# A change to a kernel

A Trainium2 kernel in raw Bass for eight cores. Each change is traced through the code before it is run; then its result is given, and at the end why.

## The inputs

From the reference program:

~~~python
kernel_name = 'mk_seq_preln_d1_jaxref_1024_02a35d'
def setup_inputs(seed: int = 0):
    np.random.seed(seed)
    _w = jnp.asarray
    def _L0_attn_setup():
        import jax, jax.numpy as jnp
        import numpy as np
        import math
        D_KEY = 64
        D_VALUE = 64
        NUM_HEADS = 16
        D_MODEL = D_VALUE * NUM_HEADS
        key = jax.random.key(seed)
        ks = jax.random.split(key, 5)
        B, N = (2, 2048)
        s = 1.0 / math.sqrt(D_MODEL)
        return {'x': jax.random.normal(ks[0], (B, N, D_MODEL), dtype=jnp.float32), 'Wq': jax.random.normal(ks[1], (D_MODEL, D_KEY * NUM_HEADS), dtype=jnp.float32) * s, 'Wk': jax.random.normal(ks[2], (D_MODEL, D_KEY * NUM_HEADS), dtype=jnp.float32) * s, 'Wv': jax.random.normal(ks[3], (D_MODEL, D_MODEL), dtype=jnp.float32) * s, 'Wp': jax.random.normal(ks[4], (D_MODEL, D_MODEL), dtype=jnp.float32) * s}
    _L0_attn_in = _L0_attn_setup()
    def _L0_ffn_setup():
        import jax, jax.numpy as jnp
        import numpy as np
        D_MODEL = 1024
        key = jax.random.key(seed)
        k_x, k_w, k_a1, k_a2 = jax.random.split(key, 4)
        x = jax.random.normal(k_x, (4, 2048, D_MODEL), dtype=jnp.float32)
        weight = jax.random.normal(k_w, (D_MODEL, D_MODEL), dtype=jnp.float32) * 0.02
        aux_weight1 = jax.random.normal(k_a1, (D_MODEL, D_MODEL), dtype=jnp.float32) * 0.02
        aux_weight2 = jax.random.normal(k_a2, (D_MODEL, D_MODEL), dtype=jnp.float32) * 0.02
        bias = jnp.zeros((D_MODEL,), dtype=jnp.float32)
        return {'x': x, 'weight': weight, 'aux_weight1': aux_weight1, 'aux_weight2': aux_weight2, 'bias': bias}
    _L0_ffn_in = _L0_ffn_setup()
    _d = {
        "L0_attn_x": _L0_attn_in["x"],
        "L0_attn_Wq": _L0_attn_in["Wq"],
        "L0_attn_Wk": _L0_attn_in["Wk"],
        "L0_attn_Wv": _L0_attn_in["Wv"],
        "L0_attn_Wp": _L0_attn_in["Wp"],
        "L0_ffn_weight": _L0_ffn_in["weight"],
        "L0_ffn_aux_weight1": _L0_ffn_in["aux_weight1"],
        "L0_ffn_aux_weight2": _L0_ffn_in["aux_weight2"],
        "L0_ffn_bias": _L0_ffn_in["bias"],
    }
    _x0 = _d["L0_attn_x"]
    _d["L0_attn_x"] = jax.random.normal(jax.random.fold_in(jax.random.key(seed), 1), (8, 2048, 1024), dtype=_x0.dtype)
    del _x0
    return _d
~~~

## The kernel

This version passes the check below. Lines that stand in the diff are not repeated here, as marked.

~~~python
import contextlib
from collections import deque
import numpy as np
import ml_dtypes
import concourse.bass as bass
import concourse.mybir as mybir
from concourse.bass_utils import run_bass_kernel_spmd
F32 = mybir.dt.float32
BF16 = mybir.dt.bfloat16
AF = mybir.ActivationFunctionType
ALU = mybir.AluOpType
AX = mybir.AxisListType
N = 2048
D = 1024
NT = N // 128
NK = D // 128
NP = 8
EPS = 1e-5
VW = 66
QC = 256
# ... lines 21 to 26 stand in the diff
NQT = QC // 128
NPV = (NQT + 1) // 2
NFILL = 8 - 2 * NSLOT - NPV
class Sem:
    def __init__(self, handle, step):
        self.h = handle
        self.step = step
        self.n = 0
    def inc(self, instr):
        instr.then_inc(self.h, self.step)
        self.n += self.step
        return (self, self.n)
def build_program():
    nc = bass.Bass("TRN2", target_bir_lowering=False)
    x_d = nc.dram_tensor("x", [N, D], F32, kind="ExternalInput").ap()
    wqkv_d = nc.dram_tensor("wqkv", [3, NP, 128, NK * 128], F32, kind="ExternalInput").ap()
    big_d = {}
    for wn in ("w1t", "w2", "w3", "wp"):
        big_d[wn] = nc.dram_tensor(wn, [128, NK * D], F32, kind="ExternalInput").ap()
    bias_d = nc.dram_tensor("bias", [1, D], F32, kind="ExternalInput").ap()
    identb_d = nc.dram_tensor("identb", [128, 128], BF16, kind="ExternalInput").ap()
    identf_d = nc.dram_tensor("identf", [128, 128], F32, kind="ExternalInput").ap()
    out_d = nc.dram_tensor("out", [N, D], F32, kind="ExternalOutput").ap()
    ctx = contextlib.ExitStack()
    E = ctx.enter_context
    with ctx:
        def sb(name, cols, dt):
            return E(nc.sbuf_tensor(name, [128, cols], dt))
        S = sb("S", NK * N, BF16)
        aoT = sb("aoT", NP * N, BF16)
        qT = [sb(f"qT{i}", N, BF16) for i in range(2)]
        kT = [sb(f"kT{i}", N, BF16) for i in range(2)]
        v = [sb(f"v{i}", NT * 2 * VW, BF16) for i in range(2)]
        P = [sb(f"P{i}", 1024, BF16) for i in range(NPB)]
        wsl = [[sb(f"w{n}{i}", NK * 128, BF16) for i in range(2)] for n in "qkv"]
        bufA = sb("bufA", NK * D, BF16)
# ... lines 63 to 71 stand in the diff
        sixteenth = sb("sixteenth", 128, F32)
        biasb = sb("biasb", D, F32)
        mhalf = sb("mhalf", 1, F32)
        st6 = [sb(f"st6_{i}", 12, F32) for i in range(4)]
        mv = sb("mv", 2 * NT, F32)
        ve = sb("ve", NT, F32)
# ... lines 78 to 83 stand in the diff
        nm2 = sb("nm2", NT, F32)
        gm = sb("gm", 2, F32)
        g2 = sb("g2", 1, F32)
        cb = [sb(f"cb{i}", 1, F32) for i in range(2)]
        rc = [sb(f"rc{i}", 2 * NQT, F32) for i in range(2)]
        S_k = S[:].rearrange("p (k n) -> p k n", k=NK)
        ao_k = aoT[:].rearrange("p (k n) -> p k n", k=NP)
        A_k = bufA[:].rearrange("p (k n) -> p k n", k=NK)
        B_k = bufB[:].rearrange("p (k n) -> p k n", k=NK)
        C_k = bufC[:].rearrange("p (k n) -> p k n", k=NK)
        wsl_k = [[w[:].rearrange("p (k n) -> p k n", k=NK) for w in ws] for ws in wsl]
        v_h = [t[:].rearrange("p (g c) -> p g c", c=VW) for t in v]
        aoT_f = aoT[:].bitcast(F32)
        bufC_f = bufC[:].bitcast(F32)
        x_tile = [aoT_f[:, D * t:D * (t + 1)] for t in range(8)]
        x_tile += [xs[:, D * t:D * (t + 1)] for t in range(6)]
        x_tile += [bufC_f[:, D * t:D * (t + 1)] for t in range(2)]
        S_f = S[:].bitcast(F32)
        xn2T = [S[:, 1024 * i:1024 * (i + 1)].rearrange("p (k n) -> p k n", k=NK) for i in range(3)]
        th = [S_f[:, 2048 + 1024 * i:2048 + 1024 * (i + 1)] for i in range(3)]
        sc = [E(nc.psum_tensor(f"sc{i}", [128, 1024], F32)) for i in range(NSLOT)]
        pv = [E(nc.psum_tensor(f"pv{i}", [128, 512], F32)) for i in range(NPV)]
        fl = [E(nc.psum_tensor(f"fl{i}", [128, 512], F32)) for i in range(NFILL)]
        bank = []
        for t in sc:
            bank += [t[:, 0:512], t[:, 512:1024]]
        PV0 = len(bank)
        bank += [t[:] for t in pv]
        FL0 = len(bank)
        bank += [t[:] for t in fl]
        bank_b = [b.bitcast(BF16) for b in bank]
        bank_free = [None] * 8
        TE, VE, SE, SP, GP = nc.tensor, nc.vector, nc.scalar, nc.sync, nc.gpsimd
        def esem(name):
            return Sem(E(nc.semaphore(name)), 1)
        def dsem(name):
# ... lines 120 to 125 stand in the diff
        d_B = [dsem(f"d_B{i}") for i in range(4)]
        d_C = [dsem(f"d_C{i}") for i in range(4)]
        d_o = [dsem(f"d_o{i}") for i in range(3)]
        waited = {}
        def need(eng, *tokens):
            for tok in tokens:
                if tok is None:
                    continue
                sem, n = tok
# ... lines 135 to 140 stand in the diff
        x_in = [(d_x[t], 16) for t in range(NT)]
        def load_slice(n, p):
            return d_w[n][p % 2].inc(GP.dma_start(wsl[n][p % 2][:], wqkv_d[n, p]))
# ... lines 144 to 154 stand in the diff
        for i in range(2):
            gp_ones = s_gp.inc(GP.memset(v[i][:], 1.0))
        def load_big(dst, sems, wn, after):
            need(GP, *after)
            got = []
            for i in range(4):
                got.append(sems[i].inc(GP.dma_start(dst[:, 2048 * i:2048 * (i + 1)],
                                                    big_d[wn][:, 2048 * i:2048 * (i + 1)])))
            return got
        ring = {"banks": list(range(8)), "i": 0}
        def next_bank():
            b = ring["banks"][ring["i"] % len(ring["banks"])]
            ring["i"] += 1
            need(TE, bank_free[b])
            return b
# ... lines 170 to 195 stand in the diff
            for j in range(4):
                t = 4 * g + j
                for k in range(NK):
# ... lines 199 to 239 stand in the diff
            for k in range(NK):
# ... lines 241 to 252 stand in the diff
            for k in range(NK):
# ... lines 254 to 265 stand in the diff
        iters = [(p, c, u) for p in range(NP) for c in range(NCQ) for u in range(NU)]
        def emit_qk(t):
# ... lines 268 to 274 stand in the diff
                for h in range(2):
                    ins = TE.matmul(sc[s][:, 512 * h + QC * i:512 * h + QC * (i + 1)],
                                    kT[p % 2][64 * h:64 * (h + 1), 128 * m:128 * (m + 1)],
                                    qT[p % 2][64 * h:64 * (h + 1), QC * c:QC * (c + 1)],
                                    start=True, stop=True, tile_position=(64 * h, 0),
                                    skip_group_check=True)
            qk_mm[t] = s_te.inc(ins)
            qk_done[p] = qk_mm[t]
        def emit_exp(t):
            p, c, u = iters[t]
            s = t % NSLOT
            need(SE, qk_mm[t], cb_in[p], pv_mm.get(t - NPB))
            exp_in[t] = s_se.inc(SE.activation(P[t % NPB][:], sc[s][:], AF.Exp,
                                               bias=cb[p % 2][:], scale=0.125))
            bank_free[2 * s] = bank_free[2 * s + 1] = exp_done[p] = exp_in[t]
        def emit_pv(t):
# ... lines 291 to 351 stand in the diff
            b = next_bank()
            need(TE, *fold["wp_in"], aoT_in[(NP - 1, (128 * t) // QC)])
# ... lines 354 to 359 stand in the diff
            wp_add[(t, fh)] = bank_free[b] = s_ve.inc(VE.tensor_add(xh, xh, bank[b]))
# ... lines 361 to 572 stand in the diff
    return nc
_NC_CACHE = {}
def _get_nc():
    if "nc" not in _NC_CACHE:
        _NC_CACHE["nc"] = build_program()
    return _NC_CACHE["nc"]
def _rows(w):
    w = np.asarray(w, dtype=np.float32)
    return np.ascontiguousarray(w.reshape(NK, 128, -1).transpose(1, 0, 2).reshape(128, -1))
def _slices(w):
    w = np.asarray(w, dtype=np.float32)
    return w.reshape(NK, 128, NP, 128).transpose(2, 1, 0, 3).reshape(NP, 128, NK * 128)
def kernel(L0_attn_x, L0_attn_Wq, L0_attn_Wk, L0_attn_Wv, L0_attn_Wp,
           L0_ffn_weight, L0_ffn_aux_weight1, L0_ffn_aux_weight2, L0_ffn_bias):
    x = np.ascontiguousarray(np.asarray(L0_attn_x, dtype=np.float32))
    shared = {
        "wqkv": np.ascontiguousarray(np.stack([_slices(L0_attn_Wq), _slices(L0_attn_Wk), _slices(L0_attn_Wv)])),
        "wp": _rows(L0_attn_Wp),
        "w1t": _rows(np.asarray(L0_ffn_weight, dtype=np.float32).T),
        "w2": _rows(L0_ffn_aux_weight1),
        "w3": _rows(L0_ffn_aux_weight2),
        "bias": np.ascontiguousarray(np.asarray(L0_ffn_bias, dtype=np.float32).reshape(1, D)),
        "identb": np.eye(128, dtype=ml_dtypes.bfloat16),
        "identf": np.eye(128, dtype=np.float32),
    }
    nc = _get_nc()
    in_maps = [{"x": np.ascontiguousarray(x[b]), **shared} for b in range(8)]
    res = run_bass_kernel_spmd(nc, in_maps, core_ids=list(range(8)))
    return np.stack([r["out"] for r in res.results], axis=0)
~~~

## The check

Each version is built for the chip and then run in the instruction-level simulator with its race detector on. The run must end, and the outputs must be finite and agree with the reference within bounds. A version can fail by a data race, a semaphore race, a deadlock, NaN or inf, wrong values, a read of memory that it has not written, or a refusal by the build. The simulator fills memory that was never written with NaN and refuses most reads of bytes that still belong to an earlier tile.

## Change 1, to the kernel above

~~~diff
--- before.py
+++ after.py
@@ -21,6 +21,7 @@
 NSLOT = 3
 BATCH = 2
 NPB = 4
+NXN = 4
 NCQ = N // QC
 MPI = 1024 // (2 * QC)
 NU = NT // MPI
@@ -63,9 +64,9 @@
         bufB = sb("bufB", NK * D, BF16)
         bufC = sb("bufC", NK * D, BF16)
         xs = sb("xs", 6 * D, F32)
-        xn = [sb(f"xn{i}", D, BF16) for i in range(3)]
+        xn = [sb(f"xn{i}", D, BF16) for i in range(NXN)]
         ao = [sb(f"ao{i}", QC, BF16) for i in range(2)]
-        sq = sb("sq", N, BF16)
+        sq = [sb(f"sq{i}", N, BF16) for i in range(2)]
         identb = sb("identb_sb", 128, BF16)
         identf = sb("identf_sb", 128, F32)
         onesb = sb("onesb", 1, BF16)
@@ -78,6 +79,7 @@
         rs = sb("rs", NT, F32)
         rs1 = sb("rs1", NT, F32)
         nm = sb("nm", NT, F32)
+        bm = sb("bm", NT, F32)
         mv2 = sb("mv2", 2 * NT, F32)
         ve2 = sb("ve2", NT, F32)
         rs2 = sb("rs2", NT, F32)
@@ -120,6 +122,7 @@
             return Sem(E(nc.semaphore(name)), 16)
         s_te, s_ve, s_se, s_gp = esem("s_te"), esem("s_ve"), esem("s_se"), esem("s_gp")
         d_c = dsem("d_c")
+        d_b = dsem("d_b")
         d_x = [dsem(f"d_x{t}") for t in range(NT)]
         d_w = [[dsem(f"d_w{n}{i}") for i in range(2)] for n in "qkv"]
         d_A = [dsem(f"d_A{i}") for i in range(4)]
@@ -135,6 +138,8 @@
                 if waited.get((eng, sem), 0) < n:
                     eng.wait_ge(sem.h, n)
                     waited[(eng, sem)] = n
+        d_c.inc(SP.dma_start(identb[:], identb_d))
+        const_in = d_c.inc(SP.dma_start(identf[:], identf_d))
         for t in range(NT):
             x_rows = x_d[128 * t:128 * (t + 1), :]
             d_x[t].inc(SP.dma_start(x_tile[t], x_rows))
@@ -144,11 +149,6 @@
         w_in = {}
         for n in (1, 0, 2):
             w_in[(n, 0)] = load_slice(n, 0)
-        GP.dma_start(identb[:], identb_d).then_inc(d_c.h, 16)
-        GP.dma_start(identf[:], identf_d).then_inc(d_c.h, 16)
-        GP.dma_start(biasb[:], bias_d.partition_broadcast(128)).then_inc(d_c.h, 16)
-        d_c.n = 48
-        const_in = (d_c, 48)
         GP.memset(mhalf[:], -0.5)
         GP.memset(sixteenth[:], -1.0 / 16.0)
         GP.memset(onesb[:], 1.0)
@@ -170,26 +170,45 @@
         S_in = [None] * 4
         k_in, q_in, v_in = {}, {}, {}
         proj_mm = {}
-        def unit_k(p, g):
-            b = next_bank()
-            need(TE, w_in[(1, p)], S_in[g])
+        sq_in = {}
+        g_mm = {}
+        def proj_mms(n, p, g, b):
+            need(TE, w_in[(n, p)], S_in[g])
             for k in range(NK):
-                ins = TE.matmul(bank[b], wsl_k[1][p % 2][:, k, :], S_k[:, k, 512 * g:512 * (g + 1)],
+                ins = TE.matmul(bank[b], wsl_k[n][p % 2][:, k, :], S_k[:, k, 512 * g:512 * (g + 1)],
                                 start=(k == 0), stop=(k == NK - 1))
-            mm = proj_mm[(1, p)] = s_te.inc(ins)
-            need(VE, mm, qk_done.get(p - 2), sq_done.get((1, p - 2)))
+                if k < NK - 1:
+                    yield 1
+            proj_mm[(n, p)] = s_te.inc(ins)
+        def square(n, src, p, g, got):
+            need(VE, got, g_mm.get((n, p - 1)))
+            cols = slice(512 * g, 512 * (g + 1))
+            sq_in[(n, p, g)] = s_ve.inc(VE.tensor_mul(sq[n][:, cols], src[p % 2][:, cols], src[p % 2][:, cols]))
+        def evict_k(p, g, b, mm):
+            need(VE, mm, qk_done.get(p - 2))
             k_in[(p, g)] = bank_free[b] = s_ve.inc(
                 VE.tensor_copy(kT[p % 2][:, 512 * g:512 * (g + 1)], bank[b]))
+            square(1, kT, p, g, k_in[(p, g)])
+        def evict_q(p, g, b, mm, eng=None):
+            if eng is SE:
+                need(SE, mm)
+                q_in[(p, g)] = bank_free[b] = s_se.inc(
+                    SE.copy(qT[p % 2][:, 512 * g:512 * (g + 1)], bank[b]))
+            else:
+                need(VE, mm, qk_done.get(p - 2))
+                q_in[(p, g)] = bank_free[b] = s_ve.inc(
+                    VE.tensor_copy(qT[p % 2][:, 512 * g:512 * (g + 1)], bank[b]))
+            square(0, qT, p, g, q_in[(p, g)])
+        def unit_k(p, g):
+            b = next_bank()
+            yield from proj_mms(1, p, g, b)
+            evict_k(p, g, b, proj_mm[(1, p)])
+            yield 1
         def unit_q(p, g):
             b = next_bank()
-            need(TE, w_in[(0, p)], S_in[g])
-            for k in range(NK):
-                ins = TE.matmul(bank[b], wsl_k[0][p % 2][:, k, :], S_k[:, k, 512 * g:512 * (g + 1)],
-                                start=(k == 0), stop=(k == NK - 1))
-            mm = proj_mm[(0, p)] = s_te.inc(ins)
-            need(VE, mm, qk_done.get(p - 2), sq_done.get((0, p - 2)))
-            q_in[(p, g)] = bank_free[b] = s_ve.inc(
-                VE.tensor_copy(qT[p % 2][:, 512 * g:512 * (g + 1)], bank[b]))
+            yield from proj_mms(0, p, g, b)
+            evict_q(p, g, b, proj_mm[(0, p)])
+            yield 1
         def unit_v(p, g):
             b = next_bank()
             need(TE, w_in[(2, p)], S_in[g])
@@ -199,41 +218,47 @@
                     ins = TE.matmul(bank[b][:, 128 * j:128 * (j + 1)], S_k[:, k, 128 * t:128 * (t + 1)],
                                     wsl_k[2][p % 2][:, k, :], start=(k == 0), stop=(k == NK - 1),
                                     skip_group_check=True)
+                    if (j, k) != (3, NK - 1):
+                        yield 0.25
             mm = proj_mm[(2, p)] = s_te.inc(ins)
             need(VE, mm, pv_done.get(p - 2), gp_ones)
             v_in[(p, g)] = bank_free[b] = s_ve.inc(VE.tensor_copy(
                 v_h[p % 2][:, 8 * g:8 * (g + 1), 0:64],
                 bank[b].rearrange("p (g c) -> p g c", c=64)))
-        sq_done = {}
-        g_mm = {}
-        def unit_g1(p):
-            b = next_bank()
-            for n, src, got in ((0, qT, q_in), (1, kT, k_in)):
-                need(VE, g_mm.get(n), *[got[(p, g)] for g in range(4)])
-                m = sq_done[(n, p)] = s_ve.inc(VE.tensor_mul(sq[:], src[p % 2][:], src[p % 2][:]))
-                need(TE, m)
+            yield 0.25
+        def run(unit):
+            for _ in unit:
+                pass
+        g_in = {}
+        cb_in = {}
+        def guard1(p, b):
+            for n in range(2):
+                need(TE, gp_ones, *[sq_in[(n, p, g)] for g in range(4)])
                 for t in range(NT):
-                    ins = TE.matmul(bank[b][:, NT * n + t:NT * n + t + 1], sq[:, 128 * t:128 * (t + 1)],
+                    ins = TE.matmul(bank[b][:, 256 + NT * n + t:256 + NT * n + t + 1],
+                                    sq[n][:, 128 * t:128 * (t + 1)],
                                     onesb[:], start=True, stop=True, skip_group_check=True)
-                g_mm[0] = g_mm[1] = s_te.inc(ins)
-            need(VE, g_mm[0], g_in.get("gm_read"))
-            g_in["gm"] = bank_free[b] = s_ve.inc(VE.tensor_reduce(
-                gm[:], bank[b][:, 0:2 * NT].rearrange("p (n t) -> p n t", n=2), AX.X, ALU.max))
-        g_in = {}
-        def unit_g2(p):
-            b = next_bank()
+                g_mm[(n, p)] = s_te.inc(ins)
+            def evict():
+                need(VE, g_mm[(1, p)], g_in.get("gm_read"))
+                g_in["gm"] = bank_free[b] = s_ve.inc(VE.tensor_reduce(
+                    gm[:], bank[b][:, 256:256 + 2 * NT].rearrange("p (n t) -> p n t", n=2), AX.X, ALU.max))
+            return evict
+        def guard2(p, b):
             need(TE, g_in["gm"], const_in)
-            mm = g_in["gm_read"] = s_te.inc(TE.transpose(bank[b][0:2, 0:128], gm[:], identf[:]))
-            need(VE, mm, g_in.get("g2_read"))
-            g_in["g2"] = bank_free[b] = s_ve.inc(VE.reduce_max(g2[0:2, :], bank[b][0:2, 0:128], axis=AX.X))
-        cb_in = {}
-        def unit_g3(p):
-            b = next_bank()
+            mm = g_in["gm_read"] = s_te.inc(TE.transpose(bank[b][0:2, 256:384], gm[:], identf[:]))
+            def evict():
+                need(VE, mm, g_in.get("g2_read"))
+                g_in["g2"] = bank_free[b] = s_ve.inc(VE.reduce_max(g2[0:2, :], bank[b][0:2, 256:384], axis=AX.X))
+            return evict
+        def guard3(p, b):
             need(TE, g_in["g2"], gp_ones)
-            mm = g_in["g2_read"] = s_te.inc(TE.matmul(bank[b][:, 0:1], sixteenth[0:2, :], g2[0:2, :],
+            mm = g_in["g2_read"] = s_te.inc(TE.matmul(bank[b][:, 256:257], sixteenth[0:2, :], g2[0:2, :],
                                                       start=True, stop=True))
-            need(VE, mm, exp_done.get(p - 2))
-            cb_in[p] = bank_free[b] = s_ve.inc(VE.tensor_copy(cb[p % 2][:], bank[b][:, 0:1]))
+            def evict():
+                need(VE, mm, exp_done.get(p - 2))
+                cb_in[p] = bank_free[b] = s_ve.inc(VE.tensor_copy(cb[p % 2][:], bank[b][:, 256:257]))
+            return evict
         fold = {"w12": [], "w123": {}}
         def unit_w12(e, ch):
             b = next_bank()
@@ -241,12 +266,15 @@
                 need(TE, A_in[k // 2], B_in[k // 2])
                 ins = TE.matmul(bank[b], B_k[:, k, 128 * e:128 * (e + 1)],
                                 A_k[:, k, 512 * ch:512 * (ch + 1)], start=(k == 0), stop=(k == NK - 1))
+                if k < NK - 1:
+                    yield 1
             fold["w12_mm"] = s_te.inc(ins)
             need(VE, fold["w12_mm"])
             fold["w12_in"] = bank_free[b] = s_ve.inc(
                 VE.tensor_copy(C_k[:, e, 512 * ch:512 * (ch + 1)], bank[b]))
-        def load_w3():
-            fold["w3_in"] = load_big(bufA, d_A, "w3", [fold["w12_mm"]])
+            if (e, ch) == (NK - 1, 1):
+                fold["w3_in"] = load_big(bufA, d_A, "w3", [fold["w12_mm"]])
+            yield 1
         def unit_w123(ct, fh):
             b = next_bank()
             need(TE, fold["w12_in"])
@@ -254,12 +282,15 @@
                 need(TE, fold["w3_in"][k // 2])
                 ins = TE.matmul(bank[b], C_k[:, k, 128 * ct:128 * (ct + 1)],
                                 A_k[:, k, 512 * fh:512 * (fh + 1)], start=(k == 0), stop=(k == NK - 1))
+                if k < NK - 1:
+                    yield 1
             fold["w123_mm"] = s_te.inc(ins)
             need(VE, fold["w123_mm"], fold["w12_mm"])
             fold["w123_in"] = bank_free[b] = s_ve.inc(
                 VE.tensor_copy(B_k[:, ct, 512 * fh:512 * (fh + 1)], bank[b]))
-        def load_wp():
-            fold["wp_in"] = load_big(bufC, d_C, "wp", [fold["w123_mm"]])
+            if (ct, fh) == (NK - 1, 1):
+                fold["wp_in"] = load_big(bufC, d_C, "wp", [fold["w123_mm"]])
+            yield 1
         qk_mm, exp_in, pv_mm = {}, {}, {}
         qk_done, exp_done, pv_done = {}, {}, {}
         norm_in, ao_mm, aoT_in = {}, {}, {}
@@ -268,7 +299,7 @@
             p, c, u = iters[t]
             s = t % NSLOT
             need(TE, bank_free[2 * s], bank_free[2 * s + 1])
-            need(TE, *[q_in[(p, g)] for g in range((QC * c) // 512, (QC * c + QC - 1) // 512 + 1)])
+            need(TE, q_in[(p, (QC * c) // 512)])
             for i in range(MPI):
                 m = MPI * u + i
                 need(TE, k_in[(p, m // 4)])
@@ -291,61 +322,63 @@
             p, c, u = iters[t]
             need(TE, exp_in[t])
             if u == 0:
-                need(TE, *[bank_free[PV0 + j] for j in range(NPV)])
+                need(TE, bank_free[PV0])
             for i in range(MPI):
                 m = MPI * u + i
                 need(TE, v_in[(p, m // 4)])
                 for qt in range(NQT):
                     for h in range(2):
-                        col = VW * ((qt % 2) * 2 + h)
+                        col = VW * (qt * 2 + h)
                         off = 512 * h + QC * i + 128 * qt
-                        ins = TE.matmul(bank[PV0 + qt // 2][:, col:col + 65],
+                        ins = TE.matmul(bank[PV0][:, col:col + 65],
                                         P[t % NPB][:, off:off + 128],
                                         v[p % 2][:, VW * (2 * m + h):VW * (2 * m + h) + 65],
-                                        start=(u == 0 and i == 0 and qt % 2 == 0 and h == 0),
+                                        start=(u == 0 and i == 0 and qt == 0 and h == 0),
                                         stop=(u == NU - 1 and i == MPI - 1), skip_group_check=True)
             pv_mm[t] = s_te.inc(ins)
             pv_done[p] = pv_mm[t]
         def emit_norm(p, c):
             i = (p * NCQ + c) % 2
+            nb = 2 * NQT
             need(VE, pv_done[p], norm_in.get((p * NCQ + c) - 2))
-            nb = min(NQT, 2) * 2
-            for j in range(NPV):
-                sums = bank[PV0 + j][:, 0:VW * nb].rearrange("p (g c) -> p g c", c=VW)
-                m = s_ve.inc(VE.reciprocal(rc[i][:, nb * j:nb * (j + 1)], sums[:, :, 64]))
+            sums = bank[PV0][:, 0:VW * nb].rearrange("p (g c) -> p g c", c=VW)
+            m = s_ve.inc(VE.reciprocal(rc[i][:], sums[:, :, 64]))
             need(VE, m, ao_mm.get((p * NCQ + c) - 2))
-            for j in range(NPV):
-                sums = bank[PV0 + j][:, 0:VW * nb].rearrange("p (g c) -> p g c", c=VW)
-                r = rc[i][:, nb * j:nb * (j + 1)].unsqueeze(2).to_broadcast([128, nb, 64])
-                m = s_ve.inc(VE.tensor_tensor(
-                    ao[i][:, 64 * nb * j:64 * nb * (j + 1)].rearrange("p (g c) -> p g c", c=64),
-                    sums[:, :, 0:64], r, ALU.mult))
-                bank_free[PV0 + j] = m
-            norm_in[p * NCQ + c] = m
-        def unit_ao(p, c):
+            norm_in[p * NCQ + c] = bank_free[PV0] = s_ve.inc(VE.tensor_tensor(
+                ao[i][:].rearrange("p (g c) -> p g c", c=64), sums[:, :, 0:64],
+                rc[i][:].unsqueeze(2).to_broadcast([128, nb, 64]), ALU.mult))
+        def turn_ao(p, c, b):
             i = (p * NCQ + c) % 2
-            b = next_bank()
             need(TE, norm_in[p * NCQ + c], const_in)
             for qt in range(NQT):
                 ins = TE.transpose(bank_b[b][:, 128 * qt:128 * (qt + 1)],
                                    ao[i][:, 128 * qt:128 * (qt + 1)], identb[:])
             ao_mm[p * NCQ + c] = s_te.inc(ins)
-            need(VE, ao_mm[p * NCQ + c])
-            aoT_in[(p, c)] = bank_free[b] = s_ve.inc(
-                VE.tensor_copy(ao_k[:, p, QC * c:QC * (c + 1)], bank_b[b][:, 0:QC]))
+            def evict():
+                need(VE, ao_mm[p * NCQ + c])
+                aoT_in[(p, c)] = bank_free[b] = s_ve.inc(
+                    VE.tensor_copy(ao_k[:, p, QC * c:QC * (c + 1)], bank_b[b][:, 0:QC]))
+            return evict
         xr = {}
         x1_in, add_done, x2_in, xn2_in, t2_mm, xn2T_in, ff_mm, tanh_in, th_in, out_in = ({} for _ in range(10))
         xn_read = {}
         wp_add = {}
+        stage = {"tail": False}
+        late = []
+        def scalar_soon(thunk):
+            if stage["tail"]:
+                thunk()
+            else:
+                late.append(thunk)
         def reload(t):
             need(SP, add_done.get(t - 6), xn_in[8 + t % 6])
             xr[t] = d_x[t].inc(SP.dma_start(xs[:, D * (t % 6):D * (t % 6 + 1)], x_d[128 * t:128 * (t + 1), :]))
         def x1_tile(t):
             return xs[:, D * (t % 6):D * (t % 6 + 1)]
         def emit_base(t):
-            need(GP, xr[t], rs1_in[t])
-            x1_in[t] = s_gp.inc(GP.tensor_scalar(x1_tile(t), x1_tile(t), rs1[:, t:t + 1], nm[:, t:t + 1],
-                                                 ALU.mult, ALU.add))
+            need(GP, xr[t], rs1_in)
+            x1_in[t] = s_gp.inc(GP.tensor_scalar(x1_tile(t), x1_tile(t), rs1[:, t:t + 1], bm[:, t:t + 1],
+                                                 ALU.mult, ALU.subtract))
         def unit_wp(t, fh):
             if fh == 0:
                 emit_base(t)
@@ -354,6 +387,8 @@
             for k in range(NK):
                 ins = TE.matmul(bank[b], ao_k[:, k, 128 * t:128 * (t + 1)],
                                 C_k[:, k, 512 * fh:512 * (fh + 1)], start=(k == 0), stop=(k == NK - 1))
+                if k < NK - 1:
+                    yield 1
             mm = s_te.inc(ins)
             need(VE, mm, x1_in[t])
             xh = x1_tile(t)[:, 512 * fh:512 * (fh + 1)]
@@ -361,212 +396,253 @@
             need(VE, wp_add[(t, fh)])
             st = st6[t % 4]
             m = s_ve.inc(VE.bn_stats(st[:, 6 * fh:6 * (fh + 1)], xh))
-            if fh == 0:
-                return
-            need(VE, m)
-            m = s_ve.inc(VE.bn_aggr(mv2[:, 2 * t:2 * t + 2], st[:]))
-            need(VE, m)
-            m = s_ve.inc(VE.tensor_scalar(ve2[:, t:t + 1], mv2[:, 2 * t + 1:2 * t + 2], EPS, None, ALU.add))
-            need(GP, m, gp_ones)
-            m = s_gp.inc(GP.tensor_tensor(rs2[:, t:t + 1], ve2[:, t:t + 1], mhalf[:], ALU.pow))
-            need(VE, m)
-            m = s_ve.inc(VE.tensor_scalar(nm2[:, t:t + 1], mv2[:, 2 * t:2 * t + 1], rs2[:, t:t + 1], -1.0,
-                                          ALU.mult, ALU.mult))
-            need(SE, m, xn_read.get(t - 3))
-            xn2_in[t] = s_se.inc(SE.activation(xn[t % 3][:], x1_tile(t), AF.Identity,
-                                               bias=nm2[:, t:t + 1], scale=rs2[:, t:t + 1]))
+            if fh == 1:
+                need(VE, m)
+                m = s_ve.inc(VE.bn_aggr(mv2[:, 2 * t:2 * t + 2], st[:]))
+                need(VE, m)
+                m = s_ve.inc(VE.tensor_scalar(ve2[:, t:t + 1], mv2[:, 2 * t + 1:2 * t + 2], EPS, None, ALU.add))
+                need(GP, m, gp_ones)
+                m = s_gp.inc(GP.tensor_tensor(rs2[:, t:t + 1], ve2[:, t:t + 1], mhalf[:], ALU.pow))
+                need(GP, m)
+                if stage["tail"]:
+                    m = s_gp.inc(GP.tensor_scalar(nm2[:, t:t + 1], mv2[:, 2 * t:2 * t + 1], rs2[:, t:t + 1],
+                                                  -1.0, ALU.mult, ALU.mult))
+                    need(SE, m, xn_read.get(t - NXN), wp_add[(t, 1)])
+                    xn2_in[t] = s_se.inc(SE.activation(xn[t % NXN][:], x1_tile(t), AF.Identity,
+                                                       bias=nm2[:, t:t + 1], scale=rs2[:, t:t + 1]))
+                else:
+                    need(GP, xn_read.get(t - NXN), wp_add[(t, 1)])
+                    xn2_in[t] = s_gp.inc(GP.tensor_scalar(xn[t % NXN][:], x1_tile(t), mv2[:, 2 * t:2 * t + 1],
+                                                          rs2[:, t:t + 1], ALU.subtract, ALU.mult))
+            yield 1
         def unit_t2(t):
             b = next_bank()
             need(TE, xn2_in[t])
             for k in range(NK):
-                ins = TE.transpose(bank_b[b][:, 128 * k:128 * (k + 1)], xn[t % 3][:, 128 * k:128 * (k + 1)],
+                ins = TE.transpose(bank_b[b][:, 128 * k:128 * (k + 1)], xn[t % NXN][:, 128 * k:128 * (k + 1)],
                                    identb[:])
+                if k < NK - 1:
+                    yield 0.25
             xn_read[t] = s_te.inc(ins)
-            need(VE, xn_read[t], ff_mm.get(t - 3), proj_mm[(0, NP - 1)], proj_mm[(1, NP - 1)],
+            eng, sem = (SE, s_se) if stage["tail"] else (VE, s_ve)
+            need(eng, xn_read[t], ff_mm.get(t - 3), proj_mm[(0, NP - 1)], proj_mm[(1, NP - 1)],
                  proj_mm[(2, NP - 1)])
-            xn2T_in[t] = bank_free[b] = s_ve.inc(
-                VE.tensor_copy(S[:, 1024 * (t % 3):1024 * (t % 3 + 1)], bank_b[b][:, 0:1024]))
+            dst, src = S[:, 1024 * (t % 3):1024 * (t % 3 + 1)], bank_b[b][:, 0:1024]
+            xn2T_in[t] = bank_free[b] = sem.inc(SE.copy(dst, src) if stage["tail"] else VE.tensor_copy(dst, src))
+            yield 0.25
         def unit_ff(t, fh):
             b = next_bank()
             need(TE, fold["w123_in"], xn2T_in[t])
             for k in range(NK):
                 ins = TE.matmul(bank[b], xn2T[t % 3][:, k, :], B_k[:, k, 512 * fh:512 * (fh + 1)],
                                 start=(k == 0), stop=(k == NK - 1))
+                if k < NK - 1:
+                    yield 1
             ff_mm[t] = s_te.inc(ins)
-            need(VE, ff_mm[t], out_in.get(t - 3), const_in)
+            need(VE, ff_mm[t], out_in.get(t - 3), bias_in)
             h = th[t % 3][:, 512 * fh:512 * (fh + 1)]
-            m = bank_free[b] = s_ve.inc(VE.tensor_add(h, bank[b], biasb[:, 512 * fh:512 * (fh + 1)]))
-            need(SE, m)
-            m = s_se.inc(SE.activation(h, h, AF.Tanh))
-            need(GP, m, wp_add[(t, fh)])
-            add_done[t] = s_gp.inc(GP.tensor_add(h, h, x1_tile(t)[:, 512 * fh:512 * (fh + 1)]))
-            if fh == 1:
-                need(SP, add_done[t])
-                out_in[t] = d_o[t % 3].inc(SP.dma_start(out_d[128 * t:128 * (t + 1), :], th[t % 3]))
-                if t + 6 < NT:
-                    reload(t + 6)
-        rs1_in = {}
+            m0 = bank_free[b] = s_ve.inc(VE.tensor_add(h, bank[b], biasb[:, 512 * fh:512 * (fh + 1)]))
+            def rest():
+                need(SE, m0)
+                m = s_se.inc(SE.activation(h, h, AF.Tanh))
+                need(GP, m, wp_add[(t, fh)])
+                add_done[t] = s_gp.inc(GP.tensor_add(h, h, x1_tile(t)[:, 512 * fh:512 * (fh + 1)]))
+                if fh == 1:
+                    need(SP, add_done[t])
+                    out_in[t] = d_o[t % 3].inc(SP.dma_start(out_d[128 * t:128 * (t + 1), :], th[t % 3]))
+                    if t + 6 < NT:
+                        reload(t + 6)
+            scalar_soon(rest)
+            yield 1
         t1_mm = {}
         xn_in = {}
-        def ln1_stats(t):
+        def ln1_norm(t):
             need(VE, x_in[t])
             st = st6[t % 4]
             for h in range(2):
                 m = s_ve.inc(VE.bn_stats(st[:, 6 * h:6 * (h + 1)], x_tile[t][:, 512 * h:512 * (h + 1)]))
-            return m
-        def ln1_rest(t, m):
             need(VE, m)
-            m = s_ve.inc(VE.bn_aggr(mv[:, 2 * t:2 * t + 2], st6[t % 4][:]))
+            m = s_ve.inc(VE.bn_aggr(mv[:, 2 * t:2 * t + 2], st[:]))
             need(VE, m)
             m = s_ve.inc(VE.tensor_scalar(ve[:, t:t + 1], mv[:, 2 * t + 1:2 * t + 2], EPS, None, ALU.add))
             need(GP, m, gp_ones)
             m = s_gp.inc(GP.tensor_tensor(rs[:, t:t + 1], ve[:, t:t + 1], mhalf[:], ALU.pow))
-            need(VE, m)
-            m = s_ve.inc(VE.tensor_scalar(nm[:, t:t + 1], mv[:, 2 * t:2 * t + 1], rs[:, t:t + 1], -1.0,
-                                          ALU.mult, ALU.mult))
-            rs1_in[t] = s_ve.inc(VE.tensor_scalar(rs1[:, t:t + 1], rs[:, t:t + 1], 1.0, None, ALU.add))
-            need(SE, m, t1_mm.get(t - 3))
-            xn_in[t] = s_se.inc(SE.activation(xn[t % 3][:], x_tile[t], AF.Identity,
-                                              bias=nm[:, t:t + 1], scale=rs[:, t:t + 1]))
+            need(GP, m)
+            if t % 2 == 0:
+                m = s_gp.inc(GP.tensor_scalar(nm[:, t:t + 1], mv[:, 2 * t:2 * t + 1], rs[:, t:t + 1], -1.0,
+                                              ALU.mult, ALU.mult))
+                need(SE, m, t1_mm.get(t - NXN))
+                xn_in[t] = s_se.inc(SE.activation(xn[t % NXN][:], x_tile[t], AF.Identity,
+                                                  bias=nm[:, t:t + 1], scale=rs[:, t:t + 1]))
+            else:
+                need(GP, t1_mm.get(t - NXN))
+                xn_in[t] = s_gp.inc(GP.tensor_scalar(xn[t % NXN][:], x_tile[t], mv[:, 2 * t:2 * t + 1],
+                                                     rs[:, t:t + 1], ALU.subtract, ALU.mult))
         def ln1_turn(t):
             b = next_bank()
             need(TE, xn_in[t], const_in)
             for k in range(NK):
-                ins = TE.transpose(bank_b[b][:, 128 * k:128 * (k + 1)], xn[t % 3][:, 128 * k:128 * (k + 1)],
+                ins = TE.transpose(bank_b[b][:, 128 * k:128 * (k + 1)], xn[t % NXN][:, 128 * k:128 * (k + 1)],
                                    identb[:])
             t1_mm[t] = s_te.inc(ins)
             need(SE, t1_mm[t])
             S_in[t // 4] = bank_free[b] = s_se.inc(SE.copy(
                 S_k[:, :, 128 * t:128 * (t + 1)], bank_b[b][:, 0:1024].rearrange("p (k n) -> p k n", k=NK)))
-        A_in = B_in = None
-        st_tok = ln1_stats(0)
+        def first_proj(g):
+            b = next_bank()
+            run(proj_mms(1, 0, g, b))
+            kk = (b, proj_mm[(1, 0)])
+            b = next_bank()
+            run(proj_mms(0, 0, g, b))
+            qq = (b, proj_mm[(0, 0)])
+            def evict():
+                evict_k(0, g, *kk)
+                evict_q(0, g, *qq, eng=SE)
+            return evict
+        evicts = {}
         for t in range(NT):
-            nxt = ln1_stats(t + 1) if t + 1 < NT else None
-            ln1_rest(t, st_tok)
-            st_tok = nxt
-            if t == 7:
-                need(GP, x_in[7])
+            ln1_norm(t)
+            if t == 9:
+                need(GP, x_in[9])
                 for n in (1, 0, 2):
                     w_in[(n, 1)] = load_slice(n, 1)
             if t >= 1:
                 ln1_turn(t - 1)
-                if (t - 1) % 4 == 3:
-                    g = (t - 1) // 4
-                    unit_k(0, g)
-                    unit_q(0, g)
-                    unit_v(0, g)
+            if t >= 5 and t % 4 == 1:
+                evicts[t + 2] = first_proj(t // 4 - 1)
+            if t in evicts:
+                evicts[t]()
         ln1_turn(NT - 1)
-        unit_k(0, 3)
-        unit_q(0, 3)
-        unit_g1(0)
-        unit_g2(0)
-        unit_g3(0)
-        unit_v(0, 3)
+        run(unit_v(0, 0))
+        first_proj(3)()
         need(GP, x_in[NT - 1])
         A_in = load_big(bufA, d_A, "w1t", [])
         B_in = load_big(bufB, d_B, "w2", [])
-        def load_pair(p):
-            for n in (1, 0, 2):
-                need(GP, proj_mm[(n, p - 2)])
-                w_in[(n, p)] = load_slice(n, p)
-        load_pair(2)
-        ring["banks"] = list(range(FL0, 8))
+        bias_in = d_b.inc(GP.dma_start(biasb[:], bias_d.partition_broadcast(128)))
+        ring["banks"] = [4, 5, 6, 7]
         ring["i"] = 0
-        work = deque()
-        def queue_pair(p):
-            todo = []
-            if p + 1 < NP:
-                for g in range(4):
-                    todo.append((8, lambda g=g: unit_k(p + 1, g)))
-                for g in range(4):
-                    todo.append((8, lambda g=g: unit_q(p + 1, g)))
-                todo.append((2, lambda: unit_g1(p + 1)))
-                todo.append((8, lambda: unit_v(p + 1, 0)))
-                todo.append((1, lambda: unit_g2(p + 1)))
-                todo.append((8, lambda: unit_v(p + 1, 1)))
-                todo.append((1, lambda: unit_g3(p + 1)))
-                todo.append((8, lambda: unit_v(p + 1, 2)))
-                todo.append((8, lambda: unit_v(p + 1, 3)))
-                if p + 3 < NP:
-                    todo.append((0, lambda: load_pair(p + 3)))
-            folds = []
-            for j in range(32):
-                if j < 16:
-                    folds.append((8, lambda j=j: unit_w12(j // 2, j % 2)))
-                else:
-                    folds.append((8, lambda j=j: unit_w123((j - 16) // 2, j % 2)))
-                if j == 15:
-                    folds.append((0, load_w3))
-                if j == 31:
-                    folds.append((0, load_wp))
-            lo = 34 * p // 7
-            hi = 34 * (p + 1) // 7
-            todo += folds[lo:hi]
-            return todo
-        tail_queue = deque()
-        tail_next = [0]
-        def push_tail(t):
-            tail_queue.append((8, lambda: unit_wp(t, 0)))
-            tail_queue.append((8, lambda: unit_wp(t, 1)))
-            if t >= 2:
-                tail_queue.append((8, lambda: unit_ff(t - 2, 0)))
-                tail_queue.append((8, lambda: unit_ff(t - 2, 1)))
-            if t >= 1:
-                tail_queue.append((2, lambda: unit_t2(t - 1)))
+        run(unit_v(0, 1))
+        guard1(0, next_bank())()
         for t in range(BATCH):
             emit_qk(t)
+        guard2(0, next_bank())()
+        need(VE, xn_in[NT - 2], xn_in[NT - 1])
+        VE.tensor_tensor(bm[:], mv[:].rearrange("p (t c) -> p t c", c=2)[:, :, 0], rs[:], ALU.mult)
+        rs1_in = s_ve.inc(VE.tensor_scalar(rs1[:], rs[:], 1.0, None, ALU.add))
+        guard3(0, next_bank())()
+        ring["banks"] = [FL0]
+        units = deque()
+        cur = []
+        def advance(cost):
+            if not cur and units:
+                cur.append(units.popleft())
+            while cur and cost > 0:
+                c = next(cur[0], None)
+                if c is None:
+                    cur.pop()
+                else:
+                    cost -= c
+        def finish():
+            if cur:
+                run(cur.pop())
+        folds = deque()
+        for j in range(16):
+            folds.append(lambda j=j: unit_w12(j // 2, j % 2))
+        for j in range(16):
+            folds.append(lambda j=j: unit_w123(j // 2, j % 2))
+        N_FOLD = [4, 4, 4, 4, 5, 6, 5]
+        def queue_pair(p):
+            units.append(unit_v(p, 2))
+            units.append(unit_v(p, 3))
+            if p + 1 == NP:
+                return
+            for g in range(4):
+                units.append(unit_k(p + 1, g))
+            for g in range(4):
+                units.append(unit_q(p + 1, g))
+            last = [lambda: unit_v(p + 1, 0), lambda: unit_v(p + 1, 1)]
+            mine = [folds.popleft() for _ in range(N_FOLD[p])]
+            for make in (mine + last if p == NP - 2 else last + mine):
+                units.append(make())
+        def push_tail(t):
+            units.append(unit_wp(t, 0))
+            if t >= 2:
+                units.append(unit_ff(t - 2, 0))
+            units.append(unit_wp(t, 1))
+            if t >= 1:
+                units.append(unit_t2(t - 1))
+            if t >= 2:
+                units.append(unit_ff(t - 2, 1))
+        def push_chunk(c):
+            for t in range((QC * c) // 128, (QC * (c + 1)) // 128):
+                push_tail(t)
+        guards = {5: guard1, 6: guard2, 7: guard3}
         n_iter = len(iters)
         PERP = NCQ * NU
-        spent, total = 0.0, 0.0
         for t0 in range(0, n_iter, BATCH):
-            p = iters[t0][0]
+            p, c, u = iters[t0]
+            step = u // BATCH
             if t0 % PERP == 0:
-                while work:
-                    work.popleft()[1]()
-                work.extend(queue_pair(p))
-                total = float(sum(w[0] for w in work))
-                spent = 0.0
-                if p == NP - 1:
+                queue_pair(p)
+                extra = len(units) - 2 * NCQ if p + 1 < NP else 0
+                if p == NP - 2:
+                    need(SP, pv_mm[t0 - 1])
                     for t in range(6):
                         reload(t)
+            if (c, step) == (1, 0) and p + 2 < NP:
+                for n in (1, 0, 2):
+                    need(GP, proj_mm[(n, p)])
+                    w_in[(n, p + 2)] = load_slice(n, p + 2)
             for t in range(t0, t0 + BATCH):
                 emit_exp(t)
+            while late:
+                late.pop(0)()
             for t in range(t0 + BATCH, min(t0 + 2 * BATCH, n_iter)):
                 emit_qk(t)
-            done = t0 % PERP + BATCH
-            if p < NP - 1:
-                while work and spent < total * done / PERP:
-                    cost, thunk = work.popleft()
-                    thunk()
-                    spent += cost
+            if step == 0:
+                advance(5)
+            elif step == 2:
+                finish()
+                b, done = None, []
+                prev = (p, c - 1) if c else (p - 1, NCQ - 1)
+                if prev[0] >= 0:
+                    b = next_bank()
+                    done.append(turn_ao(*prev, b))
+                if p + 1 < NP and c in guards:
+                    done.append(guards[c](p + 1, b))
+                for evict in done:
+                    evict()
+                if p == NP - 1 and c:
+                    push_chunk(c - 1)
             else:
-                while tail_queue and spent < 1.6 * done:
-                    cost, thunk = tail_queue.popleft()
-                    thunk()
-                    spent += cost
+                finish()
             for t in range(t0, t0 + BATCH):
                 emit_pv(t)
-                pp, c, u = iters[t]
-                if u == NU - 1:
-                    emit_norm(pp, c)
-                    item = (1, lambda pp=pp, c=c: unit_ao(pp, c))
-                    if pp < NP - 1:
-                        work.appendleft(item)
-                        total += 1
-                    else:
-                        tail_queue.appendleft(item)
-                        while 128 * (tail_next[0] + 1) <= QC * (c + 1):
-                            push_tail(tail_next[0])
-                            tail_next[0] += 1
-        ring["banks"] = list(range(FL0, 8)) + list(range(0, FL0))
-        ring["i"] = 0
-        tail_queue.append((8, lambda: unit_ff(NT - 2, 0)))
-        tail_queue.append((8, lambda: unit_ff(NT - 2, 1)))
-        tail_queue.append((2, lambda: unit_t2(NT - 1)))
-        tail_queue.append((8, lambda: unit_ff(NT - 1, 0)))
-        tail_queue.append((8, lambda: unit_ff(NT - 1, 1)))
-        while tail_queue:
-            tail_queue.popleft()[1]()
+            if step == NU // BATCH - 1:
+                emit_norm(p, c)
+            if step == 2:
+                advance(4)
+            elif step == 1 and extra > 0 and c in (1, 3):
+                extra -= 1
+                advance(8)
+                finish()
+        while late:
+            late.pop(0)()
+        finish()
+        stage["tail"] = True
+        ring["banks"] = list(range(8))
+        ring["i"] = FL0
+        for _ in range(2):
+            run(units.popleft())
+        turn_ao(NP - 1, NCQ - 1, next_bank())()
+        push_chunk(NCQ - 1)
+        units.append(unit_ff(NT - 2, 0))
+        units.append(unit_t2(NT - 1))
+        units.append(unit_ff(NT - 2, 1))
+        units.append(unit_ff(NT - 1, 0))
+        units.append(unit_ff(NT - 1, 1))
+        while units:
+            run(units.popleft())
         for s in d_o:
             SP.wait_ge(s.h, s.n)
         nc.all_engine_barrier()
~~~

### Trace

1. The hunks, in order.
- `NXN = 4`; `xn` has 4 buffers; `sq` becomes two; new `bm`, new DMA semaphore `d_b`.
- `identb`, `identf` loads move to SP on `d_c`; `biasb` loads later on `d_b`.
- Projections become generators; `square` writes `sq[n]` per 512 columns; `evict_q` may use ScalarE.
- Guards use PSUM columns 256 and up of a bank passed in; evictions are deferred.
- `w3` and `wp` loads move inside the fold units.
- PV and norm use `bank[PV0]` only; `turn_ao` defers its eviction.
- `emit_base` uses `bm` and one token `rs1_in`; layer-norm work moves partly to GpSimd; `rest` is deferred through `late`.
- New prologue, new `bm` and `rs1` instructions, new unit scheduler.

2. Constants. QC=256 gives NCQ=8, MPI=2, NU=8, NQT=2, NPV=1, NFILL=1. Banks 0-5 are `sc`, PV0=6, FL0=7. With BATCH=2, `step` runs 0 to 3. `(QC*c)//512` equals the old one-element range; `VW*(qt*2+h)` equals the old column for qt below 2.

3. `d_c`. Two DMAs increment it; `const_in` is `(d_c, 32)`, the full count, so both must land. `d_b` carries one DMA, waited at 16 by `need(VE, ..., bias_in)`.

4. `ln1_norm`. `st6[t % 4]` is rewritten at t+4; did `bn_aggr` of t finish? `need(VE, m)` directly after it waits for it. GpSimd reads `mv`: `need(GP, m, gp_ones)` waits on the `ve` token, issued after the wait on `bn_aggr`. `need(GP, m)` orders the `pow` before its GpSimd readers. `xn[t % 4]` waits `t1_mm.get(t - NXN)`; at t=4, `ln1_turn(0)` was emitted at t=1, so the token exists. `S_in[g]` holds the last ScalarE copy of the group when `first_proj(g)` runs at t=5, 9, 13 (after turns 4, 8, 12); that turn sets `S_in[g+1]`, leaving `S_in[g]` final.

5. Prologue banks, ring 0-7. Turns 0-4 take banks 0-4; `first_proj(0)` at t=5 takes 5 and 6; t=6 turn 5 takes 7; t=7 turn 6 takes 0, then the eviction sets `bank_free[5]`, `[6]`. t=8 takes 1; t=9 turn 8 takes 2, `first_proj(1)` takes 3, 4; t=10 takes 5 (evicted at t=7); t=11 takes 6, then evicts 3, 4. t=12 takes 7; t=13 takes 0, projection 1, 2; t=14 takes 3; t=15 takes 4, evicts 1, 2. Turn 15 takes 5, `unit_v(0,0)` 6, `first_proj(3)` 7 and 0. No bank is reissued before its deferred eviction is emitted. `kk` and `qq` capture their own tokens.

6. Ring [4,5,6,7]: `unit_v(0,1)` bank 4, `guard1` bank 5, `guard2` bank 6, `guard3` bank 7. `emit_qk(0)`, `(1)` use banks 0-3 behind `bank_free`. t=2 uses banks 4, 5, freed by their eviction tokens. PV waits `bank_free[6]`, the `guard2` reduce. `square` waits on the copy token `got`; `guard1` waits on all four `sq_in`.

7. The new `bm` write.
`need(VE, xn_in[NT - 2], xn_in[NT - 1])`
`VE.tensor_tensor(bm[:], mv..., rs[:], ALU.mult)`
`rs1_in = s_ve.inc(VE.tensor_scalar(rs1[:], rs[:], 1.0, None, ALU.add))`
Are all `rs` columns written first? `xn_in[15]` is an `s_gp` token, a count that includes all sixteen `pow` increments issued before it, each also followed by `need(GP, m)`. `mv` writes were each waited on VectorE. The reads are ordered.
The `bm` write has no increment of its own; GpSimd reads `bm` behind `need(GP, xr[t], rs1_in)`. The token sits on the next VectorE instruction. The Trainium skill, page "PSUM — Partial Sum Buffer", states that the VectorE queue is strict FIFO and that an increment attached to an engine instruction fires at its completion. The increment is on an engine instruction, not a sequencer one, issued behind the `bm` write; the first reader comes six pairs later, after GpSimd waits on many later tokens. Is that completion order? FIFO speaks of the queue. A firmer chain: `evict_k(1,0)` calls `square` with `need(VE, got)`, which waits for an `s_ve` count above `rs1_in`; that count does not include the `bm` write either. The order therefore rests on in-order completion on VectorE, as do the matmul groups on TensorE and the memsets behind `gp_ones`. This remains the weakest place.
Value: x·(rs+1) − mean·rs equals the old x·rs1 + nm.

8. Unit counts. Each chunk runs one unit at step 0 (`advance(5)`, finished at step 1) and one at step 2 (`advance(4)`, finished at step 3): 16 a pair. Pair p queues 2+8+2+N_FOLD: 16, 16, 16, 16, 17, 18, 17; `extra` is 0, 0, 0, 0, 1, 2, 1, taken at c=1 and 3. N_FOLD sums to 32. With no extra: c=0 v2, v3; c=1, 2 k; c=3, 4 q; c=5 v0, v1. `guard1` at c=5 finds all `sq_in`. v(p,2) finishes at step 1 before PV at step 2 needs m=8..11; v(p,3) finishes at step 3 before `emit_pv` reads m=12..15. No unit is open when `turn_ao` takes bank 7, since step 1 finished it.

9. Shared bank 7 at step 2. Transposes write bf16 columns 0:256, fp32 columns 0:128; the guard writes from 256. Both TensorE parts are emitted before either eviction, but does the `turn_ao` copy on VectorE, waiting only `ao_mm`, overlap the guard's matmuls in the same bank? `need(VE, ao_mm[...])` is its only wait. The guard's matmuls follow the transposes on TensorE, waiting `sq_in`, `gm` or `g2`, all earlier VectorE tokens. So at p=0, c=5 VectorE reads bank 7 columns 0:128 while TensorE writes columns 256:288 of bank 7, all quadrants. `waited[(VE, s_te)]` is at most `ao_mm`, below `g_mm[(0,1)]`, because the guard's eviction wait is emitted after the copy. TensorE does not wait on the copy either. The Trainium skill, page "PSUM — Partial Sum Buffer", states that two engines on one bank and quadrant collide even at disjoint columns. Nothing orders these accesses: a PSUM bank conflict.

10. Remaining places. `load_slice(n, p+2)` at c=1 waits `proj_mm[(n,p)]`, final after c=0; no q or k matmul of pair p remains. Folds: unit 15 falls in p=3, `w123` begins at p=4, `wp` loads in p=6 with `mine` first; `bufC` x tiles were long consumed. `reload` at p=6 waits `xn_in[8 + t % 6]`. In p=7, five units a chunk pair of tiles doubles to ten against two consumed, so most run in the tail; `add_done.get(t-6)` exists when `rest` calls `reload`. `unit_t2` writes `S` behind the three `proj_mm` tokens of pair 7. SBUF grows by about 6 KiB; lines 63-83 are partly left out, yet the printed buffers sum to 32+32+16+8.25+8+12+48+24+8+1+8+0.75+4.5 = 202.5 KiB, more than 5 KiB under about 208.

11. Weighing. The bank 7 conflict of step 9 is unordered on every schedule and is first met at p=0, c=5, step 2, well before any read of `bm`. The untokened `bm` write is only a possible later race. The build should accept the kernel; the forecast is a failure by a PSUM bank conflict reported as a data race.

Verdict before the run: it fails with a data race (chance of passing: 22 in 100).

### Result

The version failed with a data race.

~~~text
PsumBankConflict: PSUM bank conflict (core 0): DVE READ(fl0) and the earlier PE WRITE(fl0) both use PSUM bank 7, partitions 0-31, and nothing orders them: the earlier instruction is PE instruction #1033 and engine DVE is only synchronized with PE instructions through #1004.
Prior Instruction I-1655 :  PE Matmult out=[dt.float32@fl0_set+284:[[512, 128], [1, 1]]] in=[dt.bfloat16@onesb_set:[[1, 128], [1, 1]], dt.bfloat16@sq1_set+1536:[[2048, 128], [1, 128]]] start_tensor_calc=True stop_tensor_calc=True tile_size=(128, 128) tile_position=(0, 0) 
Current Instruction I-1660 : DVE TensorCopy out=[dt.bfloat16@aoT_set+1024:[[16384, 128], [1, 256]]] in=[dt.bfloat16@fl0_set:[[1024, 128], [1, 256]]]  update:S[s_ve]++1
~~~

## Trying a fix

Step 9 found it: PE #1033 writes `fl0` at 284 = 256 + 16 + 12, a `guard1` matmul, while the DVE copy into `aoT` at 1024 (c=4) is ordered only through #1004. Before any eviction, VectorE must wait for the last TensorE write to the shared bank.

~~~diff
--- before.py
+++ after.py
@@ -611,4 +611,5 @@
                 if p + 1 < NP and c in guards:
                     done.append(guards[c](p + 1, b))
+                need(VE, (s_te, s_te.n))
                 for evict in done:
                     evict()
~~~

At that point `s_te.n` counts the guard's last TensorE instruction, or the last transpose where no guard runs, so both VectorE reads follow every write of bank 7, and `bank_free` holds back the next writer. The guard waits only on earlier VectorE tokens, so no cycle arises. The `bm` write without its own increment and the rest of the deferred schedule could still hide a fault; in-order completion on VectorE should cover `bm`. Chance of passing: 86 in 100.

The patched version passed the check.

The run confirms that the conflict is gone; the patched version was not run on a chip. The patch cures it, giving up the overlap of the `aoT` copy with the guard's TensorE work. "VectorE must wait for the last TensorE write" names only one way: emitting that copy first, with a TensorE wait on it before the guard, would serve too. "or the last transpose where no guard runs": at p=0, c=0 the count is a QK matmul's, needless order. "only on earlier VectorE tokens": `guard2` also waits `const_in`, the others `gp_ones`.

## Why change 1 failed

The rule is bank and quadrant, not columns: by the Trainium skill, page "PSUM — Partial Sum Buffer", two engines there collide even at disjoint columns. Before the change each unit took its own `next_bank()`, which waits on `bank_free[b]`, so TensorE wrote again only after the previous eviction. On a chip, when the accesses overlap, that page reports status 1004 and mostly wrong data for the colliding reader (not run).

The trace in hindsight. Step 9 decided it.

Step 7: "six pairs later" is false; `emit_base` first reads `bm` in pair 7, after seven pairs. Step 10: "lines 63-83 are partly left out" is false; the kernel and the diff together print them. "more than 5 KiB under" omits the small buffers, 1018 bytes, giving about 203.5 KiB, 4.5 KiB under 208; the build accepted it.

The second suspicion, the `bm` write without an increment, stands unchanged in the patched version and the detector does not object; its order on a chip is not run.

To carry over. When a change packs two TensorE results into one PSUM bank and defers their evictions, check that the first eviction is ordered, by a wait on either side, with every TensorE write to the same quadrants of that bank, not only with its own producer; disjoint columns do not protect it.
